# A change to a kernel

A Trainium2 kernel in raw Bass. Each change is traced through the code before it is run; then its result is given, and at the end why.

## The inputs

From the reference program:

~~~python
kernel_name = 'mk_gnn_resnorm_d1_gnn_r64_507f1e'
_drawn_inputs = setup_inputs
def setup_inputs(seed: int=0):
    np.random.seed(seed)
    _w = jnp.asarray
    def _rec_inputs():
        import jax
        import jax.numpy as jnp
        _gk = jax.random.key(seed)
        x = -0.0003713 + 1 * jax.random.normal(jax.random.fold_in(_gk, 1), (50000, 256), jnp.float32)
        src = jax.random.randint(jax.random.fold_in(_gk, 2), (12500,), 0, 50000, jnp.int32)
        dst = jnp.minimum((50000 * jax.random.uniform(jax.random.fold_in(_gk, 3), (12500,)) ** 2.0).astype(jnp.int32), 49999)
        _o = jnp.argsort(dst, stable=True)
        src = src[_o]
        dst = dst[_o]
        edge_type_8 = jax.random.randint(jax.random.fold_in(_gk, 12), (12500,), 0, 8, jnp.int32)
        return (x, src, dst, edge_type_8)
    x, src, dst, edge_type_8 = _rec_inputs()
    def _L0_gnn_setup():
        import jax, jax.numpy as jnp
        import numpy as np
        N_NODES = 50000
        N_EDGES = 12500
        IN_FEAT = 256
        OUT_FEAT = 256
        NUM_RELS = 8
        ALPHA = 0.5
        key = jax.random.key(seed)
        k1, k2, k3, k4, k5, k6 = jax.random.split(key, 6)
        x = jax.random.normal(k1, (N_NODES, IN_FEAT), dtype=jnp.float32)
        edge_index = jax.random.randint(k2, (2, N_EDGES), 0, N_NODES, dtype=jnp.int64)
        edge_type = jax.random.randint(k3, (N_EDGES,), 0, NUM_RELS, dtype=jnp.int64)
        gain = float(np.sqrt(2.0))
        lim_w = gain * float(np.sqrt(6.0 / (IN_FEAT + OUT_FEAT)))
        weight = jax.random.uniform(k4, (NUM_RELS, IN_FEAT, OUT_FEAT), dtype=jnp.float32, minval=-lim_w, maxval=lim_w)
        loop_weight = jax.random.uniform(k5, (IN_FEAT, OUT_FEAT), dtype=jnp.float32, minval=-lim_w, maxval=lim_w)
        h_bias = jnp.zeros((OUT_FEAT,), dtype=jnp.float32)
        return {'edge_index': edge_index, 'x': x, 'edge_type': edge_type, 'weight': weight, 'h_bias': h_bias, 'loop_weight': loop_weight}
    _L0_gnn_all = _L0_gnn_setup()
    _L0_gnn_in = {k: v for k, v in _L0_gnn_all.items() if k in ('weight', 'h_bias', 'loop_weight')}
    del _L0_gnn_all
    return {'x': x, 'src': src, 'dst': dst, 'edge_type_8': edge_type_8, 'L0_gnn_weight': _L0_gnn_in['weight'], 'L0_gnn_h_bias': _L0_gnn_in['h_bias'], 'L0_gnn_loop_weight': _L0_gnn_in['loop_weight']}
def setup_inputs(seed=0):
    import zlib
    import numpy as np
    out = dict(_drawn_inputs(seed))
    spreads = {'L0_gnn_h_bias': (0.0, 0.1)}
    factors = {}
    for name, (base, spread) in spreads.items():
        noise = np.random.default_rng([zlib.crc32(name.encode()), seed]).standard_normal(out[name].shape)
        drawn = base * np.exp(spread * noise) if base else spread * noise
        out[name] = jnp.asarray(drawn.astype(out[name].dtype))
    for name, factor in factors.items():
        out[name] = (out[name] * factor).astype(out[name].dtype)
    return out
~~~

## The kernel

This version passes the check below. Parts that the changes do not touch are left out, as marked.

~~~python
from contextlib import ExitStack
import numpy as np
import concourse.bass as bass
from concourse import mybir
ALU = mybir.AluOpType
ACT = mybir.ActivationFunctionType
F32 = mybir.dt.float32
F32R = mybir.dt.float32r
F16 = mybir.dt.float16
I32 = mybir.dt.int32
AX_X = mybir.AxisListType.X
P = 128
SKIP = 1 << 20
EPS = 1e-5
RUN = P - 1
XT_RING = 4
Y_RING = 6
BLOCK_RING = 4
ROWS_RING = 6
OUT_RING = 3
# ... lines 21 to 52 stand in the diff
    N, D = x.shape
    E = src.shape[0]
    R = weight.shape[0]
    KT = D // P
    C = float(np.float32(0.5) ** np.float32(0.5))
    EC = -(-E // P)
    EROWS, EREST = E // EC, E % EC
    MT = (E + R * (P - 1)) // P
    MPAIRS = -(-MT // 2)
    MTP = 2 * MPAIRS
    FT = -(-E // RUN)
    FTP = FT + FT % 2
    GROUPS = EC // GROUP
    assert GROUPS * GROUP == EC
    BROWS = 4 * P
    BLOCKS = -(-N // BROWS)
    LAST_P = (N - (BLOCKS - 1) * BROWS) // 4
    assert (BLOCKS - 1) * BROWS + 4 * LAST_P == N and KT == 2
    MAIN = 2 * BLOCKS
    COLS = 4 * BLOCKS
    slots = schedule(MAIN, MPAIRS, FT)
    PAIRS = MAIN + MPAIRS
# ... lines 75 to 81 stand in the diff
    LISTS_DONE = LISTS_AT + 6
    FGROUPS = -(-FT // 4)
    group_end = {f_at[min(4 * n + 3, FT - 1)]: n for n in range(FGROUPS)}
    def splits(q):
        return max(0, q - HOLD)
    bank, freed_by = [], []
# ... lines 88 to 95 left out
    WINDOWS = 10
    CHUNKS = FTP // WINDOWS
    assert CHUNKS * WINDOWS == FTP and CHUNKS % 2 == 0 and WINDOWS <= 4 * BLOCK_RING
    UNIT = 8
# ... lines 100 to 110 stand in the diff
    padded_dst = nc.dram_tensor("padded_dst", (KEYS,), I32).ap()
    with ExitStack() as ctx:
        def sb(name, shape, dt):
            return ctx.enter_context(nc.sbuf_tensor(name, shape, dt))
        def sem(name):
            return ctx.enter_context(nc.semaphore(name))
# ... lines 117 to 119 left out
        w_main = sb("w_main", [P, KT * D], F32)
        w_high = sb("w_high", [P, KT * D], F32R)
        w_low = sb("w_low", [P, KT * D], F32R)
        x_in = sb("x_in", [P, BLOCK_RING, 4, D], F32)
        y_out = sb("y_out", [P, BLOCK_RING, 4, D], F32)
# ... lines 125 to 132 left out
        ident = sb("ident", [P, P], F32)
        upper = sb("upper", [P, P], F32)
        ones = sb("ones", [P, P], F32)
        ones_r = sb("ones_r", [P, P], F32R)
        bias_high = sb("bias_high", [P, D], F32R)
        bias_b = sb("bias_b", [P, D], F32)
        bias_rows = sb("bias_rows", [P, 2 * D], F32R)
        src_at = sb("src_at", [P, MTP], I32)
        edge_at = sb("edge_at", [P, MTP], I32)
        fix_at = sb("fix_at", [P, FTP], I32)
# ... lines 143 to 153 stand in the diff
        fix_rstd = sb("fix_rstd", [P, 2, 4], F32)
# ... lines 155 to 158 left out
        zero = sb("zero", [P, 2 * D], F32)
# ... lines 160 to 170 left out
        lane_of = keys[:, :, :, :].rearrange("p a b d -> p (a b d)")[:, 0:GROUP * P].bitcast(F16).rearrange("p (c l) -> p c l", l=P)
        sort_space = gathered[:, :, :].rearrange("p a d -> p (a d)").bitcast(F16)
# ... lines 173 to 178 stand in the diff
        lo_of_last = same[:, :, :].rearrange("p a d -> p (a d)").bitcast(F16).rearrange("p (c l) -> p c l", l=P)
# ... lines 180 to 187 left out
        rel_f, pos_f, e1_f, dead, node_lo, node_hi = (scratch(EC) for _ in range(6))
# ... lines 189 to 196 left out
        lane_iota = scratch(P // 2).bitcast(F16)
# ... lines 198 to 206 left out
        w_mean = scratch(2 * KT)
        xt_ps = [ctx.enter_context(nc.psum_tensor(f"xt_ps{i}", [P, 2 * D], F32)) for i in range(2)]
        y_ps = [ctx.enter_context(nc.psum_tensor(f"y_ps{i}", [P, 2 * D], F32)) for i in range(Y_RING)]
# ... lines 210 to 214 left out
        bias_in = sem("bias_in")
        loop_in = sem("loop_in")
# ... lines 217 to 224 left out
        lo_built = sem("lo_built")
        columns_built = sem("columns_built")
        flag_grouped = sem("flag_grouped")
# ... lines 228 to 239 left out
        w_ready = sem("w_ready")
# ... lines 241 to 249 left out
        raw_moved = sem("raw_moved")
# ... lines 251 to 260 left out
        held_masked = sem("held_masked")
# ... lines 262 to 267 stand in the diff
        keys_filled = sem("keys_filled")
# ... lines 269 to 279 left out
        fix_scattered = [sem(f"fix_scattered{i}") for i in range(4)]
# ... lines 281 to 304 left out
        def wait(eng, s, value):
            if value > 0:
                eng.wait_ge(s, value)
# ... lines 308 to 311 left out
        def block_rows(table, b):
            return table[b * BROWS:b * BROWS + 4 * block_parts(b), :].rearrange("(p t) d -> p t d", t=4)
        def lane_mask(c):
            if c < 64:
                return lo_of[:, c, :]
            return lo_of_more[:, c - 64, :] if c < 96 else lo_of_last[:, c - 96, :]
# ... lines 318 to 321 left out
        def gathers_done(j):
            return 16 * sum(len(message_tiles(i)) for i in range(j % ROWS_RING, j + 1, ROWS_RING))
        def scatters_done(j):
            return 16 * sum(len(message_tiles(i)) for i in range(j % OUT_RING, j + 1, OUT_RING))
        def group_tiles(n):
            return range(4 * n, min(4 * n + 4, FT))
# ... lines 328 to 334 stand in the diff
            return y_ps[bank[q]][:, t * D:(t + 1) * D]
# ... lines 336 to 342 stand in the diff
        masks = [w_rel[:, b * WINDOWS * P:(b + 1) * WINDOWS * P].rearrange("p (j m) -> p j m", m=P) for b in range(2)]
# ... lines 344 to 359 stand in the diff
        block = ctx.enter_context(nc.Block())
        @block.sync
        def _(sp):
            def load_block(b):
# ... lines 364 to 373 stand in the diff
                sp.dma_start(tile[EROWS:EROWS + 1, 0:EREST], table[EROWS * EC:E].rearrange("(p c) -> p c", p=1)).then_inc(arrived, 16)
            sp.dma_start(w_main[:, :].rearrange("p (k n) -> p k n", k=KT), loop_weight.rearrange("(k p) n -> p k n", p=P)).then_inc(loop_in, 16)
            sp.dma_start(bias_b[:, :], bias.partition_broadcast(P)).then_inc(bias_in, 16)
            for b in range(BLOCK_RING):
                load_block(b)
            sp.dma_start(w_rel[:, :].rearrange("p (r k n) -> p r k n", r=R, k=KT), weight.rearrange("r (k p) n -> p r k n", p=P)).then_inc(rel_weights_in, 16)
# ... lines 380 to 390 left out
            sp.dma_start(message_rows[E + 1:MROWS, :].rearrange("(p t) d -> p (t d)", t=2), zero[0:pads // 2, :]).then_inc(pads_out, 16)
            sp.wait_ge(pads_out, 16 * (5 + (tail > whole)))
            windows = bass.AP(tensor=padded_dst.tensor, offset=0, ap=[[RUN, FTP], [1, P]])
            after = bass.AP(tensor=padded_dst.tensor, offset=1, ap=[[RUN, FTP], [1, P]])
            def load_keys(u):
                sp.dma_start(keys[:, u % 2, :, 1:P], padded_dst[u * UNIT * RUN + 1:(u + 1) * UNIT * RUN + 1].rearrange("(t k) -> t k", k=RUN).partition_broadcast(P)).then_inc(keys_loaded[u % 2], 16)
# ... lines 397 to 428 stand in the diff
            with sp.If(needs_repair(sp)):
                sp.wait_ge(repair_open, 1)
                with sp.Fori(0, FTP) as i:
                    sp.wait_ge(own_keys_used, i + 1)
                    past(sp, sp_past)
# ... lines 434 to 441 left out
        def _(pool):
# ... lines 443 to 481 left out
            def gather_fix(i):
                blocks = blocks_for(i) if i < EARLY else BLOCKS
                rows = min(N, blocks * BROWS)
                wait_stored(blocks)
                nc.gpsimd.indirect_dma_start(y_fix[:, i % FIX_RING, :], None, out[0:rows, :],
                                             bass.IndirectOffsetOnAxis(ap=fix_at[:, i:i + 1], axis=0),
                                             bounds_check=rows - 1, oob_is_err=False).then_inc(fix_gathered[(i // 4) % 4], 16)
            def scatter_fix(i):
                nc.gpsimd.indirect_dma_start(out, bass.IndirectOffsetOnAxis(ap=fix_at[:, i:i + 1], axis=0),
# ... lines 491 to 500 stand in the diff
            early_fix = 0
            for j in range(MPAIRS):
# ... lines 503 to 512 stand in the diff
                pool.wait_ge(message_moved, j + 1)
# ... lines 514 to 526 stand in the diff
                pool.wait_ge(scattered[j % OUT_RING], scatters_done(j))
# ... lines 528 to 542 left out
        def _(dve):
            steps = [0]
            def link(ins):
                steps[0] += 1
                ins.then_inc(dve_step, 1)
                dve.wait_ge(dve_step, steps[0])
# ... lines 549 to 573 left out
            link(nc.vector.tensor_tensor(node_hi[:, :], node_hi_i[:, :], node_i[:, :], ALU.add))
# ... lines 575 to 580 stand in the diff
            nc.vector.tensor_scalar(src_low[:, :], src_i[:, :], 1023, None, ALU.bitwise_and)
# ... lines 582 to 587 stand in the diff
            link(nc.vector.tensor_copy(tiles_f[:, :], tiles_i[:, :]))
            link(nc.vector.tensor_tensor_scan(incl[:, :], tiles_f[:, :], tiles_f[:, :], 0.0, ALU.add, ALU.max))
            link(nc.vector.tensor_tensor(start[:, :], incl[:, :], tiles_f[:, :], ALU.subtract))
            link(nc.vector.scalar_tensor_tensor(out=offset[:, :], in0=start[:, :], scalar=float(P), in1=prior[:, :], op0=ALU.mult, op1=ALU.subtract))
            link(nc.vector.scalar_tensor_tensor(out=count[:, :], in0=offset[:, :], scalar=-1.0, in1=misc_ps[:, 0:R], op0=ALU.add, op1=ALU.add))
# ... lines 593 to 600 left out
            def build_sort(k):
                cols = slice(k * GROUP, (k + 1) * GROUP)
                to = slice((k % 2) * GROUP, (k % 2 + 1) * GROUP)
                wait(dve, group_sorted, k - 1)
                nc.vector.tensor_tensor(one_tile[:, to, :], lane_iota[:, 0:MTP].unsqueeze(1).broadcast_to([P, GROUP, MTP]),
                                        tile_h[:, cols].unsqueeze(2).broadcast_to([P, GROUP, MTP]), ALU.is_equal).then_inc(tiles_marked, 1)
                nc.vector.tensor_tensor(lane_of[:, to, :], lane_iota[:, :].unsqueeze(1).broadcast_to([P, GROUP, P]),
                                        lane_h[:, cols].unsqueeze(2).broadcast_to([P, GROUP, P]), ALU.is_equal)
# ... lines 609 to 641 stand in the diff
            nc.vector.tensor_scalar(found_high[:, :], found[:, MTP:2 * MTP], 63, 10, ALU.bitwise_and, ALU.logical_shift_left)
            nc.vector.tensor_scalar(found_low[:, :], found[:, MTP:2 * MTP], 6, None, ALU.logical_shift_right)
            link(nc.vector.tensor_scalar(found_edge[:, :], found[:, 2 * MTP:3 * MTP], 4, None, ALU.logical_shift_left))
            nc.vector.tensor_tensor(src_at[:, :], found_high[:, :], found[:, 0:MTP], ALU.add).then_inc(list_ready, 1)
            link(nc.vector.tensor_tensor(found_edge[:, :], found_edge[:, :], found_low[:, :], ALU.add))
# ... lines 647 to 657 left out
            def low(q):
# ... lines 659 to 661 left out
                nc.vector.tensor_tensor(xt_low[:, q % XT_RING, :], xt_ps[q % 2][:, :], xt_high[:, q % XT_RING, :].bitcast(F32), ALU.subtract).then_inc(low_done, 1)
            def take_stats(m):
                b = m // 2
                wait(dve, moments, b - 3 - HELD)
                dve.wait_ge(product, m_at[m] + 1)
# ... lines 667 to 676 stand in the diff
                dve.wait_ge(stats_done, 2 * (b - HELD) + 2)
                for i in range(4):
                    last = nc.vector.bn_aggr(mean_var[:, slot, i, :], stats[:, slot, i, :])
                last.then_inc(moments, 1)
                dve.wait_ge(moments, b - HELD + 1)
                nc.vector.tensor_tensor(masked[:, slot, :], mean_var[:, slot, :, 1], no_edge[:, 4 * b:4 * b + 4], ALU.mult).then_inc(masked_ready, 1)
            def aggregate_held(b):
                slot = ln_slot(b)
                dve.wait_ge(held_stats, 2 * b + 2)
                for i in range(4):
                    last = nc.vector.bn_aggr(mean_var[:, slot, i, :], stats[:, slot, i, :])
                last.then_inc(held_moments, 1)
                dve.wait_ge(held_moments, b + 1)
                nc.vector.tensor_tensor(masked[:, slot, :], mean_var[:, slot, :, 1], no_edge[:, 4 * b:4 * b + 4], ALU.mult).then_inc(held_masked, 1)
            def reciprocals(b):
                dve.wait_ge(std_ready, b - HELD + 1)
                wait(dve, normed, 2 * (b - HELD - 3))
# ... lines 694 to 699 stand in the diff
                    dve.wait_ge(keys_filled, i // UNIT + 1)
                wait(dve, f_product, i - WINDOW_RING + 1)
                nc.vector.tensor_scalar(same[:, i % WINDOW_RING, :], keys[:, (i // UNIT) % 2, i % UNIT, :], row_key[:, i:i + 1], None, ALU.is_equal).then_inc(same_built, 1)
            def add_rows(i):
                dve.wait_ge(fix_gathered[(i // 4) % 4], fix_gathers(i // 4))
# ... lines 705 to 708 left out
            def fix_take_stats(i):
                dve.wait_ge(f_summed, i + 1)
                n = i // 4
                nc.vector.bn_stats(fix_stats[:, n % 2, i % 4, :], y_fix[:, i % FIX_RING, :]).then_inc(f_stats, 1)
            def fix_aggregate(n):
                dve.wait_ge(f_stats, group_tiles(n)[-1] + 1)
                for k in range(len(group_tiles(n))):
                    last = nc.vector.bn_aggr(fix_mean_var[:, n % 2, k, :], fix_stats[:, n % 2, k, :])
# ... lines 717 to 752 left out
            low(HOLD)
            low(HOLD + 1)
            dve.wait_ge(flag_grouped, GROUPS)
            nc.vector.tensor_copy(column_f[:, :], flag_ps).then_inc(flags_ready, 1)
            dve.wait_ge(flags_ready, 1)
# ... lines 758 to 797 stand in the diff
                nc.vector.tensor_copy(edge_key[:, :], row_key[:, :]).then_inc(edge_key_ready, 1)
# ... lines 799 to 803 left out
                with dve.Fori(0, FTP) as i:
# ... lines 805 to 820 left out
                    with dve.Fori(0, CHUNKS // 2) as c:
                        for half in range(2):
                            dve.wait_ge(chunk_used, i * CHUNKS + c * 2 + half + 1)
                            past(dve, dve_past)
                            for k in range(WINDOWS):
                                last = nc.vector.tensor_scalar(masks[half][:, k, :], own_keys, edge_key[:, bass.ds((c * 2 + half) * WINDOWS + k, 1)], None, ALU.is_equal)
# ... lines 827 to 842 left out
        def _(act):
            def copy_xt(q):
# ... lines 845 to 853 left out
                nc.scalar.activation(to, xt_ps[q % 2][:, :], ACT.Copy).then_inc(copied, 1)
            def flag_group(k):
                wait(act, flag_grouped, k - 1)
                for c, slot in group_columns(k):
                    last = nc.scalar.activation(column_of[:, slot, :], column_f[:, :], ACT.Sign, bias=node_hi[:, c:c + 1])
# ... lines 859 to 866 stand in the diff
                nc.scalar.activation(w_rel_high[:, at_part], w_rel[:, at_part], ACT.Copy).then_inc(rel_high, 1)
            def deviation(b):
                slot = ln_slot(b)
                act.wait_ge(masked_ready, b - HELD + 1)
                nc.scalar.activation(std[:, slot, :], masked[:, slot, :], ACT.Sqrt, bias=eps[:, 0:1]).then_inc(std_ready, 1)
            def deviation_held(b):
                slot = ln_slot(b)
                act.wait_ge(held_masked, b + 1)
                nc.scalar.activation(std[:, slot, :], masked[:, slot, :], ACT.Sqrt, bias=eps[:, 0:1]).then_inc(held_std, 1)
            def norm(m):
                b = m // 2
                act.wait_ge(scale_ready, b - HELD + 1)
                if m % 2 == 0:
                    act.wait_ge(stored[b % BLOCK_RING], 16 * (b // BLOCK_RING))
                for t in range(2):
# ... lines 882 to 893 stand in the diff
                if j >= OUT_RING:
                    act.wait_ge(scattered[j % OUT_RING], scatters_done(j - OUT_RING))
                slot = j % OUT_RING
                nc.scalar.activation(message_out[:, 2 * slot:2 * slot + 2, :], y_ps[bank[q]][:, :].rearrange("p (t d) -> p t d", t=2),
                                     ACT.Copy, scale=C).then_inc(message_moved, 1)
# ... lines 899 to 904 left out
            def fill_keys(u):
                act.wait_ge(keys_loaded[u % 2], 16 * (u // 2 + 1))
                nc.scalar.activation(keys[:, u % 2, :, 0], keys[:, u % 2, :, RUN], ACT.Copy).then_inc(keys_filled, 1)
# ... lines 908 to 917 left out
            nc.scalar.activation(raw_scale[:, :], zero[:, 0:1], ACT.Sqrt, bias=eps[:, 0:1]).then_inc(scale_made, 1)
# ... lines 919 to 921 left out
            startup(flag_group, lambda k: None, raw_move, 1)
# ... lines 923 to 954 stand in the diff
                    act.wait_ge(repair_turned, i + 1)
                    past(act, act_past)
                    nc.scalar.activation(repair_xt[:, 0:D], xt_ps[0][:, 0:D], ACT.Copy).then_inc(repair_copied, 1)
# ... lines 958 to 964 left out
        def _(pe):
            def turn(q):
                if q >= PAIRS:
                    return
                kind, n, _ = slots[q]
# ... lines 970 to 980 left out
                for t in range(2):
                    for k in range(KT):
                        at_column = t * D + k * P
                        last = nc.tensor.transpose(xt_ps[q % 2][:, at_column:at_column + parts], rows[t][:, k * P:(k + 1) * P], ident[0:parts, 0:parts])
# ... lines 985 to 993 left out
            def multiply(q, offsets):
# ... lines 995 to 1008 left out
                for t in range(2):
# ... lines 1010 to 1013 left out
                    for k in range(KT):
                        first, end = kind == "g" and k == 0, k == KT - 1 and (kind == "g" or t == 1)
                        high, low = xt_high[:, q % XT_RING, :], xt_low[:, q % XT_RING, :]
                        ws = slice(k * D, (k + 1) * D)
                        if held:
                            last = part(xt_full[:, q % OUT_RING, :], w_main[:, ws], k, False, end)
# ... lines 1020 to 1026 left out
                        last = part(high, w_h[:, ws], k, False, end)
                last.then_inc(product, 1)
            def fix(i):
                pe.wait_ge(message_loaded[i % WINDOW_RING], 16 * (i // WINDOW_RING + 1))
                pe.wait_ge(same_built, i + 1)
                wait(pe, carried, i)
                if i < 2:
                    wait_freed(f_freed_by[i])
                wait(pe, f_summed, i - 1)
# ... lines 1036 to 1042 stand in the diff
            def sort_group(k):
                pe.wait_ge(masks_sorted, k + 1)
                for c, slot in group_columns(k):
                    last = nc.tensor.matmul(sorted_ps, lane_of[:, slot, :], tile_of[:, slot, :, :].rearrange("p v m -> p (v m)"), start=c == 0, stop=c == EC - 1)
                last.then_inc(group_sorted, 1)
# ... lines 1048 to 1057 left out
            nc.tensor.matmul(misc_ps[:, R:2 * R], ones[:, :], count[:, :], start=True, stop=True).then_inc(counts_summed, 1)
# ... lines 1059 to 1068 stand in the diff
                        pe.wait_ge(rel_split, 8)
# ... lines 1070 to 1075 stand in the diff
                    nc.tensor.transpose(misc_ps[:, 256:256 + FTP], key_at[0:FTP, :], ident[0:FTP, 0:FTP])
                    pe.wait_ge(disorder_ready, 1)
                    nc.tensor.matmul(misc_ps[:, 384:385], ones[0:FTP, :], disorder[0:FTP, :], start=True, stop=True).then_inc(keys_turned, 1)
            with pe.If(needs_repair(pe)):
                pe.wait_ge(repair_open, 1)
                pe.sem_inc(chunk_used, 2)
                with pe.Fori(0, FTP) as i:
                    pe.wait_ge(repair_gathered, 16 * i + 16)
                    past(pe, pe_past)
                    for k in range(KT):
                        last = nc.tensor.transpose(xt_ps[0][:, k * P:(k + 1) * P], gathered[:, 0, k * P:(k + 1) * P], ident[:, :])
# ... lines 1087 to 1092 left out
                    with pe.Fori(0, CHUNKS // 2) as c:
                        for half in range(2):
# ... lines 1095 to 1097 left out
                            for k in range(WINDOWS):
                                last = nc.tensor.matmul(to, masks[half][:, k, :], message_chunk[half][:, k, :], start=False, stop=False)
# ... lines 1100 to 1102 left out
def kernel(**inputs):
# ... lines 1104 to 1107 left out
    for name in _INS:
        a = np.ascontiguousarray(inputs[name])
        arrays[f"in_{name}"] = a
        args.append(nc.dram_tensor(f"in_{name}", a.shape, mybir.dt.from_np(a.dtype), kind="ExternalInput").ap())
    args.append(nc.dram_tensor("out_rows", inputs["x"].shape, F32, kind="ExternalOutput").ap())
# ... lines 1113 to 1115 left out
~~~

## The check

Each version is built for the chip and then run in the instruction-level simulator with its race detector on. The run must end, and the outputs must be finite and agree with the reference within bounds. A version can fail by a data race, a semaphore race, a deadlock, NaN or inf, wrong values, a read of memory that it has not written, or a refusal by the build. The simulator fills memory that was never written with NaN and refuses most reads of bytes that still belong to an earlier tile.

## Change 1, to the kernel above

~~~diff
--- before.py
+++ after.py
@@ -21,32 +21,34 @@
 FIX_RING = 16
 WINDOW_RING = 8
 GROUP = 7
-HOLD = 8
-PAUSE = 8
-TAIL = 8
+HOLD = 28
+LEAD = 4
+MIXED = 74
+PAUSE = 6
+TAIL = 7
 STORE_LATE = 6
+POOL_LANES = 8
 def schedule(mains, messages, fixes):
-    slots = [("m", m, None) for m in range(HOLD + 6)]
-    m = HOLD + 6
-    with_f = fixes - TAIL
-    blocks = (mains - m - PAUSE - with_f) // 2
+    slots = [("m", m, ()) for m in range(HOLD + LEAD)]
+    m = HOLD + LEAD
     done = 0
     for g in range(messages):
-        slots.append(("g", g, None))
-        while done < (g + 1) * blocks // messages:
-            slots += [("m", m, None), ("m", m + 1, None)]
+        slots.append(("g", g, ()))
+        while done < (g + 1) * (MIXED // 2) // messages:
+            slots += [("m", m, ()), ("m", m + 1, ())]
             m += 2
             done += 1
-    while m < mains - with_f:
-        slots.append(("m", m, None))
+    for _ in range(PAUSE):
+        slots.append(("m", m, ()))
         m += 1
-    f = 0
+    f, rest, first = 0, mains - m, m
     while m < mains:
-        slots.append(("m", m, f))
+        until = (m + 1 - first) * (fixes - TAIL) // rest
+        slots.append(("m", m, tuple(range(f, until))))
+        f = until
         m += 1
-        f += 1
     while f < fixes:
-        slots.append(("-", None, f))
+        slots.append(("-", None, (f,)))
         f += 1
     return slots
 def gnn_layernorm_kernel(nc, x, src, dst, rel, weight, bias, loop_weight, out):
@@ -75,7 +77,7 @@
     assert all(slots[q][0] != "-" for q in range(PAIRS))
     m_at = {n: q for q, (k, n, _) in enumerate(slots) if k == "m"}
     g_at = {n: q for q, (k, n, _) in enumerate(slots) if k == "g"}
-    f_at = {f: q for q, (_, _, f) in enumerate(slots) if f is not None}
+    f_at = {f: q for q, (_, _, fs) in enumerate(slots) for f in fs}
     block_end = {m_at[2 * b + 1]: b for b in range(BLOCKS)}
     HELD = HOLD // 2
     LISTS_AT = HOLD + 4
@@ -100,11 +102,12 @@
     UNITS = -(-FTP // UNIT)
     KEYS = 1 + UNITS * UNIT * RUN + 1
     MROWS = FTP * RUN + 1
-    AHEAD = 12
+    AHEAD = 8
+    late_at = {g_at[4 + 3 * b]: b for b in range(HELD)}
     def blocks_for(i):
-        s = g_at[MPAIRS - ROWS_RING + i // 2] - 8 if i < AHEAD else f_at[4 * (i // 4) - AHEAD + 3] - 4
+        s = g_at[MPAIRS - 4 + i // 2] - 5 if i < AHEAD else g_at[MPAIRS - 1] - 3 if i < AHEAD + 4 else f_at[4 * (i // 4) - 9] - 3
         return max(b + 1 for e, b in block_end.items() if e <= s)
-    EARLY = FT - 5
+    EARLY = (FT - TAIL) // 4 * 4
     EARLY_STEP = BROWS * (blocks_for(EARLY - 1) - blocks_for(AHEAD - 1)) // (EARLY - AHEAD)
     EARLY_ROW = min(BROWS * blocks_for(i) - EARLY_STEP * i for i in range(EARLY))
     message_rows = nc.dram_tensor("message_rows", (MROWS, D), F32).ap()
@@ -143,11 +146,11 @@
         row_key = sb("row_key", [P, FTP], F32)
         w_offset = sb("w_offset", [1, MTP], I32)
         no_edge = sb("no_edge", [P, COLS], F32)
-        stats = sb("stats", [P, 8, 4, 6], F32)
-        mean_var = sb("mean_var", [P, 8, 4, 2], F32)
-        masked = sb("masked", [P, 8, 4], F32)
-        std = sb("std", [P, 8, 4], F32)
-        rstd = sb("rstd", [P, 8, 4], F32)
+        stats = sb("stats", [P, 6, 4, 6], F32)
+        mean_var = sb("mean_var", [P, 6, 4, 2], F32)
+        masked = sb("masked", [P, 6, 4], F32)
+        std = sb("std", [P, 6, 4], F32)
+        rstd = sb("rstd", [P, 6, 4], F32)
         fix_stats = sb("fix_stats", [P, 2, 4, 6], F32)
         fix_mean_var = sb("fix_mean_var", [P, 2, 4, 2], F32)
         fix_std = sb("fix_std", [P, 2, 4], F32)
@@ -173,6 +176,7 @@
         tile_of = sort_space[:, 0:2 * GROUP * FIELDS * MTP].rearrange("p (c v m) -> p c v m", v=FIELDS, m=MTP)
         one_tile = sort_space[:, 2 * GROUP * FIELDS * MTP:2 * GROUP * (FIELDS + 1) * MTP].rearrange("p (c m) -> p c m", m=MTP)
         column_of = sb("column_of", [P, 2 * GROUP, COLS + 2], F16)
+        late = column_of[:, :, :].rearrange("p c j -> p (c j)")[:, 0:4 * BROWS * D // P].bitcast(F32).rearrange("p (b t d) -> p b t d", t=4, d=D)
         xt_full = message_out[:, :, :].rearrange("p (a t) d -> p a (t d)", t=2)
         lo_of = y_fix[:, :, :].rearrange("p a d -> p (a d)")[:, 0:32 * P].bitcast(F16).rearrange("p (c l) -> p c l", l=P)
         lo_of_more = message_in[:, :, :].rearrange("p a d -> p (a d)").bitcast(F16).rearrange("p (c l) -> p c l", l=P)
@@ -262,6 +266,9 @@
         held_std = sem("held_std")
         held_scale = sem("held_scale")
         held_normed = sem("held_normed")
+        late_loaded = [sem(f"late_loaded{i}") for i in range(2)]
+        late_stored = [sem(f"late_stored{i}") for i in range(2)]
+        lo_built_pool = sem("lo_built_pool")
         stored = [sem(f"stored{i}") for i in range(BLOCK_RING)]
         message_loaded = [sem(f"message_loaded{i}") for i in range(WINDOW_RING)]
         keys_loaded = [sem(f"keys_loaded{i}") for i in range(2)]
@@ -328,7 +335,7 @@
         def fix_gathers(n):
             return 16 * sum(len(group_tiles(i)) for i in range(n % 4, n + 1, 4))
         def ln_slot(b):
-            return 4 + b if b < HELD else b % 4
+            return 4 + b % 2 if b < HELD else b % 4
         def y_tile(m, t):
             return y_out[:, (m // 2) % BLOCK_RING, 2 * (m % 2) + t, :]
         def product_tile(q, t):
@@ -336,7 +343,7 @@
         def f_tile(i):
             return y_ps[4 + i % 2][:, 0:D]
         def at_slot(s):
-            return slots[s] if 0 <= s < len(slots) else ("-", None, None)
+            return slots[s] if 0 <= s < len(slots) else ("-", None, ())
         PART = R * KT * D // 8
         WINDOWS_AT = g_at[MPAIRS - 1] + 6
         message_chunk = [buffer[:, :, :, :].rearrange("p b t d -> p (b t) d") for buffer in (x_in, y_out)]
@@ -344,16 +351,14 @@
         repair_y = y_fix[:, 0, :]
         repair_xt = xt_full[:, 0, :]
         def startup(step_f, step_s, step_m, late):
-            sorts = 0
-            for k in range(GROUPS):
-                step_f(k)
-                while sorts < GROUPS and 2.5 + 4 * sorts < 4.9 * (k - 3):
-                    step_s(sorts)
-                    sorts += 1
-                if 0 <= k - late - 2 < HOLD:
-                    step_m(k - late - 2)
-            for k in range(sorts, GROUPS):
-                step_s(k)
+            for k in range(GROUPS + 4):
+                if k < GROUPS:
+                    step_f(k)
+                if 2 <= k < GROUPS + 2:
+                    step_s(k - 2)
+                for m in range(2 * (k - 1 - late), 2 * (k - late)):
+                    if 0 <= m < HOLD:
+                        step_m(m)
         def needs_repair(eng):
             eng.wait_ge(flag_ready, 1)
             return eng.value_load(repair_flag[0:1, 0:1], min_val=0, max_val=1 << 20) > 0
@@ -364,10 +369,18 @@
                 sp.dma_start(x_in[0:block_parts(b), b % BLOCK_RING, :, :], block_rows(x, b)).then_inc(x_loaded[b % BLOCK_RING], 16)
             def store_block(b):
                 if b < HELD:
-                    sp.wait_ge(held_normed, 2 * b + 2)
+                    sp.wait_ge(raw_moved, 2 * b + 2)
                 else:
                     sp.wait_ge(normed, 2 * (b - HELD) + 2)
                 sp.dma_start(block_rows(out, b), y_out[0:block_parts(b), b % BLOCK_RING, :, :]).then_inc(stored[b % BLOCK_RING], 16)
+            def load_late(b):
+                if b >= 2:
+                    sp.wait_ge(late_stored[b % 2], 16 * (b // 2))
+                sp.wait_ge(stored[b % BLOCK_RING], 16 * (b // BLOCK_RING + 1))
+                sp.dma_start(late[:, b % 2, :, :], block_rows(out, b)).then_inc(late_loaded[b % 2], 16)
+            def store_late(b):
+                sp.wait_ge(held_normed, 2 * b + 2)
+                sp.dma_start(block_rows(out, b), late[:, b % 2, :, :]).then_inc(late_stored[b % 2], 16)
             sp.wait_ge(dve_consts, 4)
             for tile, table, arrived in ((rel_i, rel, rel_in), (dst_i, dst, dst_in), (src_i, src, src_in)):
                 sp.dma_start(tile[0:EROWS, :], table[0:EROWS * EC].rearrange("(p c) -> p c", c=EC)).then_inc(arrived, 16)
@@ -397,32 +410,39 @@
             def load_window(i):
                 sp.dma_start(message_in[:, i % WINDOW_RING, :], message_rows[i * RUN:i * RUN + P, :]).then_inc(message_loaded[i % WINDOW_RING], 16)
             for s in range(len(slots) + STORE_LATE):
-                kind, n, f = at_slot(s)
+                kind, n, fs = at_slot(s)
                 if kind == "m" and n % 2 and n // 2 + BLOCK_RING < BLOCKS:
                     sp.wait_ge(turned, s + 1)
                     load_block(n // 2 + BLOCK_RING)
-                if 2 * HOLD - 2 <= s < 3 * HOLD - 2 and s % 2 == 0:
-                    store_block((s - 2 * HOLD + 2) // 2)
+                if s < HOLD + 5 and s >= 5 and s % 2:
+                    store_block((s - 5) // 2)
                 if s - STORE_LATE in block_end and s - STORE_LATE >= HOLD:
                     store_block(block_end[s - STORE_LATE])
-                if s == HOLD:
+                if s == HOLD + 2:
+                    sp.wait_ge(flag_grouped, GROUPS)
                     sp.wait_ge(group_sorted, GROUPS)
                     sp.dma_start(key_i[0:FTP, :], windows).then_inc(keys_in, 16)
                     sp.dma_start(next_i[0:FTP, :], after).then_inc(keys_in, 16)
                     for u in range(2):
                         load_keys(u)
+                if s - 7 in late_at:
+                    store_late(late_at[s - 7])
+                if s + 4 in late_at:
+                    load_late(late_at[s + 4])
                 if s == WINDOWS_AT:
                     for j in range(MPAIRS - OUT_RING, MPAIRS):
                         sp.wait_ge(scattered[j % OUT_RING], scatters_done(j))
                     for i in range(6):
                         load_window(i)
-                if f is not None:
+                for f in fs:
                     if f + 6 < FT:
                         wait(sp, f_product, f - 1)
                         load_window(f + 6)
                     if f % UNIT == UNIT - 1 and f // UNIT + 2 < UNITS:
                         sp.wait_ge(same_built, f + 1)
                         load_keys(f // UNIT + 2)
+            for i in range(2):
+                sp.wait_ge(late_stored[i], 16 * ((HELD - 1 - i) // 2 + 1))
             for i in range(BLOCK_RING):
                 sp.wait_ge(stored[i], 16 * ((BLOCKS - 1 - i) // BLOCK_RING + 1))
             message_windows = bass.AP(tensor=message_rows.tensor, offset=0, ap=[[RUN * D, FTP], [D, P], [1, D]])
@@ -491,10 +511,10 @@
                                              y_fix[:, i % FIX_RING, :], None,
                                              bounds_check=N - 1, oob_is_err=False).then_inc(fix_scattered[(i // 4) % 4], 16)
             pool.wait_ge(nodes_ready, 2)
-            for k in range(GROUPS):
+            for k in range(POOL_LANES, GROUPS):
                 for c in range(k * GROUP, (k + 1) * GROUP):
                     last = nc.gpsimd.tensor_scalar(lane_mask(c), lane_iota[:, :], node_lo[:, c:c + 1], None, ALU.is_equal)
-                last.then_inc(lo_built, 1)
+                last.then_inc(lo_built_pool, 1)
             pool.wait_ge(list_ready, 2)
             for j in range(ROWS_RING):
                 gather(j)
@@ -503,10 +523,12 @@
                 if j + ROWS_RING < MPAIRS:
                     pool.wait_ge(turned, g_at[j] + 1)
                     gather(j + ROWS_RING)
-                else:
+                if j >= MPAIRS - 4:
                     if early_fix == 0:
                         pool.wait_ge(fix_lists_ready, 2)
                         pool.wait_ge(flags_ready, 2)
+                        for i in range(2):
+                            pool.wait_ge(late_stored[i], 16 * ((HELD - 1 - i) // 2 + 1))
                     for i in range(early_fix, early_fix + 2):
                         gather_fix(i)
                     early_fix += 2
@@ -514,13 +536,13 @@
                 scatter(j)
             assert early_fix == AHEAD
             for n in range(FGROUPS):
+                for i in group_tiles(n + 2):
+                    if i == 4 * (n + 2) and n >= 2:
+                        pool.wait_ge(fix_scattered[(n - 2) % 4], fix_gathers(n - 2))
+                    gather_fix(i)
                 for i in group_tiles(n):
                     pool.wait_ge(f_normed, i + 1)
                     scatter_fix(i)
-                for i in group_tiles(n + 3):
-                    if i == 4 * (n + 3) and n >= 1:
-                        pool.wait_ge(fix_scattered[(n - 1) % 4], fix_gathers(n - 1))
-                    gather_fix(i)
             for n in range(FGROUPS - 4, FGROUPS):
                 pool.wait_ge(fix_scattered[n % 4], fix_gathers(n))
             for j in range(MPAIRS - OUT_RING, MPAIRS):
@@ -575,6 +597,28 @@
             nc.vector.tensor_copy(node_lo[:, :], lo_i[:, :]).then_inc(nodes_ready, 1)
             nc.vector.tensor_scalar(node_hi[:, :], node_hi[:, :], -1.0, 0.5, ALU.mult, ALU.add).then_inc(nodes_ready, 1)
             dve.wait_ge(nodes_ready, 2)
+            dve.wait_ge(loop_in, 16)
+            dve.wait_ge(bias_in, 16)
+            link(nc.vector.tensor_scalar(w_main[:, :], w_main[:, :], C, None, ALU.mult))
+            for k in range(KT):
+                d = w_main[:, k * D + k * P:k * D + k * P + P]
+                link(nc.vector.tensor_tensor(d, d, ident[:, :], ALU.add))
+            wm = w_main[:, :].rearrange("p (k n) -> p k n", k=KT)
+            nc.vector.tensor_reduce(w_mean[:, 0:KT], wm, AX_X, ALU.add)
+            link(nc.vector.tensor_reduce(w_mean[:, KT:KT + 1], bias_b[:, :], AX_X, ALU.add))
+            link(nc.vector.tensor_scalar(w_mean[:, 0:KT + 1], w_mean[:, 0:KT + 1], 1.0 / D, None, ALU.mult))
+            for k in range(KT):
+                d = w_main[:, k * D:(k + 1) * D]
+                nc.vector.tensor_scalar(d, d, w_mean[:, k:k + 1], None, ALU.subtract)
+            nc.vector.tensor_copy(bias_rows[:, :], zero[:, :])
+            nc.vector.tensor_copy(ones_r[:, :], ones[:, :])
+            link(nc.vector.tensor_scalar(bias_b[:, :], bias_b[:, :], w_mean[:, KT:KT + 1], None, ALU.subtract))
+            nc.vector.tensor_copy(bias_rows[0:1, :].rearrange("p (t d) -> p t d", t=2), bias_b[0:1, :].unsqueeze(1).broadcast_to([1, 2, D]))
+            nc.vector.tensor_copy(bias_high[:, :], bias_b[:, :])
+            link(nc.vector.tensor_copy(w_high[:, :], w_main[:, :]))
+            nc.vector.tensor_tensor(bias_rows[32:33, :].rearrange("p (t d) -> p t d", t=2), bias_b[32:33, :].unsqueeze(1).broadcast_to([1, 2, D]),
+                                    bias_high[32:33, :].bitcast(F32).unsqueeze(1).broadcast_to([1, 2, D]), ALU.subtract).then_inc(w_ready, 1)
+            nc.vector.tensor_tensor(w_low[:, :], w_main[:, :], w_high[:, :].bitcast(F32), ALU.subtract).then_inc(w_ready, 1)
             link(nc.vector.tensor_tensor_scan(running[:, :], onehot[:, :], onehot[:, :], 0.0, ALU.add, ALU.max))
             nc.vector.tensor_copy(prior[:, 1:R], rn[:, 0:R - 1, EC - 1])
             dve.wait_ge(src_in, 32)
@@ -582,6 +626,12 @@
             link(nc.vector.tensor_scalar(src_high[:, :], src_i[:, :], 10, None, ALU.logical_shift_right))
             nc.vector.tensor_copy(fields[:, :, 0], src_low[:, :])
             nc.vector.tensor_tensor(fields[:, :, 1], src_high[:, :], edge_low[:, :], ALU.add)
+            def build_lanes(k):
+                for c in range(k * GROUP, (k + 1) * GROUP):
+                    last = nc.vector.tensor_scalar(lane_mask(c), lane_iota[:, :], node_lo[:, c:c + 1], None, ALU.is_equal)
+                last.then_inc(lo_built, 1)
+            for k in range(2):
+                build_lanes(k)
             dve.wait_ge(counts_summed, 1)
             link(nc.vector.tensor_scalar(tot_i[:, :], misc_ps[:, R:2 * R], float(P - 1), None, ALU.add))
             link(nc.vector.tensor_scalar(tiles_i[:, :], tot_i[:, :], 7, None, ALU.logical_shift_right))
@@ -609,33 +659,10 @@
                 dve.wait_ge(tiles_marked, k + 1)
                 nc.vector.tensor_tensor(tile_of[:, to, :, :], one_tile[:, to, :].unsqueeze(2).broadcast_to([P, GROUP, FIELDS, MTP]),
                                         fields[:, cols, :].unsqueeze(3).broadcast_to([P, GROUP, FIELDS, MTP]), ALU.mult).then_inc(masks_sorted, 1)
-            def prepare_weights():
-                dve.wait_ge(loop_in, 16)
-                dve.wait_ge(bias_in, 16)
-                link(nc.vector.tensor_scalar(w_main[:, :], w_main[:, :], C, None, ALU.mult))
-                for k in range(KT):
-                    d = w_main[:, k * D + k * P:k * D + k * P + P]
-                    link(nc.vector.tensor_tensor(d, d, ident[:, :], ALU.add))
-                wm = w_main[:, :].rearrange("p (k n) -> p k n", k=KT)
-                nc.vector.tensor_reduce(w_mean[:, 0:KT], wm, AX_X, ALU.add)
-                link(nc.vector.tensor_reduce(w_mean[:, KT:KT + 1], bias_b[:, :], AX_X, ALU.add))
-                link(nc.vector.tensor_scalar(w_mean[:, 0:KT + 1], w_mean[:, 0:KT + 1], 1.0 / D, None, ALU.mult))
-                for k in range(KT):
-                    d = w_main[:, k * D:(k + 1) * D]
-                    nc.vector.tensor_scalar(d, d, w_mean[:, k:k + 1], None, ALU.subtract)
-                nc.vector.tensor_copy(bias_rows[:, :], zero[:, :])
-                nc.vector.tensor_copy(ones_r[:, :], ones[:, :])
-                link(nc.vector.tensor_scalar(bias_b[:, :], bias_b[:, :], w_mean[:, KT:KT + 1], None, ALU.subtract))
-                nc.vector.tensor_copy(bias_rows[0:1, :].rearrange("p (t d) -> p t d", t=2), bias_b[0:1, :].unsqueeze(1).broadcast_to([1, 2, D]))
-                nc.vector.tensor_copy(bias_high[:, :], bias_b[:, :])
-                link(nc.vector.tensor_copy(w_high[:, :], w_main[:, :]))
-                nc.vector.tensor_tensor(bias_rows[32:33, :].rearrange("p (t d) -> p t d", t=2), bias_b[32:33, :].unsqueeze(1).broadcast_to([1, 2, D]),
-                                        bias_high[32:33, :].bitcast(F32).unsqueeze(1).broadcast_to([1, 2, D]), ALU.subtract).then_inc(w_ready, 1)
-                nc.vector.tensor_tensor(w_low[:, :], w_main[:, :], w_high[:, :].bitcast(F32), ALU.subtract).then_inc(w_ready, 1)
             for k in range(GROUPS):
                 build_sort(k)
-                if k == 1:
-                    prepare_weights()
+                if k + 2 < POOL_LANES:
+                    build_lanes(k + 2)
             nc.vector.tensor_copy(iota_f[:, :], iota_i[:, :])
             dve.wait_ge(group_sorted, GROUPS)
             link(nc.vector.tensor_copy(found[:, :], sorted_ps))
@@ -667,10 +694,11 @@
                 for t in range(2):
                     last = nc.vector.bn_stats(stats[:, ln_slot(b), 2 * (m % 2) + t, :], product_tile(m_at[m], t))
                 last.then_inc(stats_done, 1)
-            def take_held_stats(m):
-                dve.wait_ge(raw_moved, m + 1)
-                for t in range(2):
-                    last = nc.vector.bn_stats(stats[:, ln_slot(m // 2), 2 * (m % 2) + t, :], y_tile(m, t))
+            def take_held_stats(b, half):
+                if half == 0:
+                    dve.wait_ge(late_loaded[b % 2], 16 * (b // 2 + 1))
+                for t in range(2 * half, 2 * half + 2):
+                    last = nc.vector.bn_stats(stats[:, ln_slot(b), t, :], late[:, b % 2, t, :])
                 last.then_inc(held_stats, 1)
             def aggregate(b):
                 slot = ln_slot(b)
@@ -694,6 +722,7 @@
                 nc.vector.reciprocal(rstd[:, ln_slot(b), :], std[:, ln_slot(b), :]).then_inc(scale_ready, 1)
             def reciprocals_held(b):
                 dve.wait_ge(held_std, b + 1)
+                wait(dve, held_normed, 2 * (b - 1))
                 nc.vector.reciprocal(rstd[:, ln_slot(b), :], std[:, ln_slot(b), :]).then_inc(held_scale, 1)
             def same_keys(i):
                 if i == 0 or i % UNIT == 0:
@@ -758,40 +787,40 @@
             link(nc.vector.tensor_tensor(edges_diff[:, :], column_f[:, 1:COLS + 1], column_f[:, 0:COLS], ALU.subtract))
             nc.vector.tensor_scalar(no_edge[:, :], edges_diff[:, :], 0.5, None, ALU.is_lt).then_inc(flags_ready, 1)
             dve.wait_ge(flags_ready, 2)
-            take_held_stats(0)
-            take_held_stats(1)
             dve.wait_ge(scale_made, 1)
             for s in range(HOLD, len(slots) + 6):
-                kind, n, f = at_slot(s)
-                kind_before, before, f_before = at_slot(s - 1)
-                if s < 2 * HOLD and s % 2 == 0:
-                    aggregate_held((s - HOLD) // 2)
-                if s < 2 * HOLD and s % 2 == 1:
-                    reciprocals_held((s - HOLD) // 2)
+                kind, n, fs = at_slot(s)
+                kind_before, before, fs_before = at_slot(s - 1)
                 if s - 2 in block_end and s - 2 >= HOLD:
                     reciprocals(block_end[s - 2])
+                if s - 2 in late_at:
+                    reciprocals_held(late_at[s - 2])
                 if s - 3 in group_end:
                     fix_reciprocals(group_end[s - 3])
                 low(s + 2)
-                if s < 2 * HOLD - 2:
-                    take_held_stats(s - HOLD + 2)
                 if kind_before == "m" and s > HOLD:
                     take_stats(before)
                 if s - 3 in group_end:
                     fix_shifts(group_end[s - 3])
                 if s - 1 in block_end and s > HOLD:
                     aggregate(block_end[s - 1])
-                if f_before is not None:
-                    fix_take_stats(f_before)
+                for f in fs_before:
+                    fix_take_stats(f)
                 if s - 1 in group_end:
                     fix_aggregate(group_end[s - 1])
-                if f is not None:
+                for f in fs:
                     add_rows(f)
                 if s == f_at[0] - 3:
                     for i in range(3):
                         same_keys(i)
-                if f is not None and f + 3 < FT:
-                    same_keys(f + 3)
+                for f in fs:
+                    if f + 3 < FT:
+                        same_keys(f + 3)
+                if s in late_at:
+                    take_held_stats(late_at[s], 0)
+                if s - 1 in late_at:
+                    take_held_stats(late_at[s - 1], 1)
+                    aggregate_held(late_at[s - 1])
                 prepare_lists(s - LISTS_AT)
             with dve.If(needs_repair(dve)):
                 dve.wait_ge(repair_open, 1)
@@ -859,8 +888,11 @@
                 last.then_inc(columns_built, 1)
             def raw_move(m):
                 copy_xt(m + 2)
+                b = m // 2
                 act.wait_ge(product, m + 1)
-                nc.scalar.activation(y_out[:, m // 2, 2 * (m % 2):2 * (m % 2) + 2, :], y_ps[bank[m]][:, :].rearrange("p (t d) -> p t d", t=2), ACT.Copy).then_inc(raw_moved, 1)
+                if m % 2 == 0:
+                    wait(act, stored[b % BLOCK_RING], 16 * (b // BLOCK_RING))
+                nc.scalar.activation(y_out[:, b % BLOCK_RING, 2 * (m % 2):2 * (m % 2) + 2, :], y_ps[bank[m]][:, :].rearrange("p (t d) -> p t d", t=2), ACT.Copy).then_inc(raw_moved, 1)
             def split_high(k):
                 act.wait_ge(rel_weights_in, 16)
                 at_part = slice(k * PART, (k + 1) * PART)
@@ -882,12 +914,11 @@
                     i = 2 * (m % 2) + t
                     last = nc.scalar.activation(y_tile(m, t), product_tile(m_at[m], t), ACT.Copy, scale=rstd[:, ln_slot(b), i:i + 1])
                 last.then_inc(normed, 1)
-            def norm_held(m):
-                b = m // 2
+            def norm_held(b, half):
                 act.wait_ge(held_scale, b + 1)
-                for t in range(2):
-                    i = 2 * (m % 2) + t
-                    last = nc.scalar.activation(y_tile(m, t), y_tile(m, t), ACT.Copy, scale=rstd[:, ln_slot(b), i:i + 1])
+                for t in range(2 * half, 2 * half + 2):
+                    y = late[:, b % 2, t, :]
+                    last = nc.scalar.activation(y, y, ACT.Copy, scale=rstd[:, ln_slot(b), t:t + 1])
                 last.then_inc(held_normed, 1)
             def move_message(q, j):
                 act.wait_ge(product, q + 1)
@@ -923,32 +954,33 @@
             for k in range(8):
                 split_high(k)
             for s in range(HOLD, len(slots) + 8):
-                kind, n, f = at_slot(s)
-                if s < 2 * HOLD and s % 2 == 1:
-                    deviation_held((s - HOLD) // 2)
+                kind, n, fs = at_slot(s)
                 if s - 2 in block_end and s - 2 >= HOLD:
                     deviation(block_end[s - 2])
+                if s - 2 in late_at:
+                    deviation_held(late_at[s - 2])
                 if s - 2 in group_end:
                     fix_deviation(group_end[s - 2])
                 copy_xt(s + 2)
-                if f is not None:
+                for f in fs:
                     carry(f)
-                if HOLD + 2 <= s < 2 * HOLD + 2:
-                    norm_held(s - HOLD - 2)
                 if s - 2 in block_end and s - 2 >= HOLD:
                     norm(2 * block_end[s - 2])
                 if s - 3 in block_end and s - 3 >= HOLD:
                     norm(2 * block_end[s - 3] + 1)
                 if at_slot(s - 1)[0] == "g":
                     move_message(s - 1, at_slot(s - 1)[1])
-                for late in (3, 4):
-                    if s - late in group_end:
-                        for i in list(group_tiles(group_end[s - late]))[2 * (late - 3):2 * (late - 2)]:
+                for after in (3, 4):
+                    if s - after in late_at:
+                        norm_held(late_at[s - after], after - 3)
+                    if s - after in group_end:
+                        for i in list(group_tiles(group_end[s - after]))[2 * (after - 3):2 * (after - 2)]:
                             fix_norm(i)
                 if s == f_at[0] - 5:
                     fill_keys(0)
-                if f is not None and f % UNIT == 2 and f // UNIT + 1 < UNITS and (f // UNIT + 1) * UNIT < FT:
-                    fill_keys(f // UNIT + 1)
+                for f in fs:
+                    if f % UNIT == 2 and (f // UNIT + 1) * UNIT < FT:
+                        fill_keys(f // UNIT + 1)
             with act.If(needs_repair(act)):
                 act.wait_ge(repair_open, 1)
                 with act.Fori(0, FTP) as i:
@@ -1036,7 +1068,10 @@
                 nc.tensor.matmul(f_tile(i), same[:, i % WINDOW_RING, :], message_in[:, i % WINDOW_RING, :], start=True, stop=True).then_inc(f_product, 1)
             def flag_group(k):
                 pe.wait_ge(columns_built, k + 1)
-                pe.wait_ge(lo_built, k + 1)
+                if k < POOL_LANES:
+                    pe.wait_ge(lo_built, k + 1)
+                else:
+                    pe.wait_ge(lo_built_pool, k - POOL_LANES + 1)
                 for c, slot in group_columns(k):
                     last = nc.tensor.matmul(flag_ps, lane_mask(c), column_of[:, slot, :], start=c == 0, stop=c == EC - 1)
                 last.then_inc(flag_grouped, 1)
@@ -1059,10 +1094,10 @@
             startup(flag_group, sort_group, first_pair, 0)
             pe.wait_ge(offsets_ready, 1)
             for s in range(HOLD, len(slots)):
-                kind, n, f = slots[s]
+                kind, n, fs = slots[s]
                 turn(s + 2)
-                if f is not None:
-                    fix(f)
+                if fs:
+                    fix(fs[0])
                 offsets = None
                 if kind == "g":
                     if n == 0:
@@ -1070,6 +1105,8 @@
                     offsets = [pe.value_load(w_offset[0:1, 2 * n + t:2 * n + t + 1], min_val=0, max_val=(R - 1) * KT * D) for t in range(2)]
                 if kind != "-":
                     multiply(s, offsets)
+                for f in fs[1:]:
+                    fix(f)
                 if s == LISTS_AT + 2:
                     pe.wait_ge(keys_ready, 1)
                     nc.tensor.transpose(misc_ps[:, 128:128 + FTP], key_f[0:FTP, :], ident[0:FTP, 0:FTP])
~~~

### Trace

1. The hunks in order.
- Constants and `schedule`: HOLD 28, LEAD 4, MIXED 74, PAUSE 6, TAIL 7; a slot now carries a tuple of fixes.
- `f_at` is built from tuples. `late_at` is new. AHEAD is 8; `blocks_for` and EARLY change.
- stats, mean_var, masked, std and rstd go from 8 to 6 slots; `ln_slot` of a held block is `4 + b % 2`.
- `late` is a view of column_of; semaphores late_loaded, late_stored and lo_built_pool are added.
- `startup` is re-interleaved.
- Sync: held blocks are stored raw, reloaded into `late` and stored again.
- Pool builds lane masks 8..13 only; fix gathers run two groups ahead and wait on late_stored.
- DVE: weights are prepared earlier, lanes 0..7 are built here, held stats come from `late`, and the loops go over `fs`.
- ACT: raw_move waits on `stored`, norm_held works on `late`, fill_keys loops over `fs`.
- PE: flag_group picks between two semaphores; the first fix goes before multiply, the others after.

2. Sizes. E=12500 gives EC=98, GROUPS=14, MT=105, MPAIRS=53, FT=99, FTP=100. N=50000 gives BLOCKS=98, MAIN=196. HELD=14.

3. Schedule by hand. Slots 0..31 are mains. Then come 53 messages with 37 main pairs (m reaches 106), then 6 pause mains (m=112). The rest is 84 mains carrying `(m + 1 - first) * 92 // 84` fixes: the first main gives f0, the 11th gives f10 and f11, and the last (m=195) ends at 92. The last main's index is 32+53+74+6+83 = 248. Slots 249..255 hold f92..f98, one each. PAIRS=249, so the assertion on "-" holds.

4. Does `late` fit in column_of? The buffer has 14*394 = 5516 halves and the view takes 4096, which is 2*4*256 floats. Old readers are PE flag groups. The first load_late is at s = g_at[4]-4 = 36, after `sp.wait_ge(flag_grouped, GROUPS)` at s=30. Closed by that wait.

5. Is the `late` ring of two safe? load_late(b) waits `late_stored[b % 2]` for 16*(b//2), which counts the stores of b-2 and before. That store is issued at late_at[b-2]+7, and the load at late_at[b]-4. Three messages span at least 7 slots, so late_at[b] is at least 14 past late_at[b-2], and the store precedes the load in sync's program. The out rows are read only after `stored[b % BLOCK_RING]` reaches 16*(b//4+1). No cycle here.

6. Held slots 4 and 5: can b overwrite b-2? `reciprocals_held` waits `held_normed` for 2*(b-1), so rstd is free. masked is rewritten after DVE waited held_std for b-2, which ACT raises after reading masked. In order.

7. Raw stores. Sync stores block (s-5)//2 for odd s from 5 to 31, blocks 0..13. raw_move(8) waits stored[0] for 16; store 0 is issued at s=5 after turned 6, which needs nothing from main 8. Block 14's norm waits stored[2] for 48, meaning blocks 2, 6 and 10. Satisfiable.

8. Startup. At trip k PE runs flag_group(k), sort_group(k-2) and mains 2k-2, 2k-1; ACT runs columns k and moves 2k-4, 2k-3. Main 2k-2 needs the copy made by raw_move(2k-4) in ACT's trip k, which needs only PE's trip k-1. DVE's build_lanes(k) follows build_sort(k-2), which waits group_sorted k-3; PE's trip k-2 has run sort groups up to k-4, so k-3 have finished. lo_built counts to 8, lo_built_pool to 6, matching `k - POOL_LANES + 1`. No cycle. What fills lane_iota is in lines left out.

9. Weight preparation moved up: its waits on loop_in and bias_in went with it, and those loads are issued before any store. `ident` and `zero` have writers in lines left out.

10. Early fix gathers. At j=49 Pool waits late_stored for 112 each; block 13's late store is at sync step g_at[43]+7, and ACT's norm for it is earlier still. All message gathers were issued by j=46. Tiles 0 and 1 need blocks ending by g_at[49]-5, stored by sync step g_at[49]+1. No dependence on scatter 49 appears.

11. Middle of the fix phase. Group n+2 is gathered after group n-1 is scattered. For n=1, tiles 12..15 follow f_normed 4, raised at ACT seven slots past the first fix slot, while add_rows(12) is at eleven past. y_fix reuse is guarded by `fix_scattered[(n - 2) % 4]`. In order.

12. Can the first gather that needs all blocks be met? EARLY = (99-7)//4*4 = 92, so tile 92 takes `blocks ... else BLOCKS` = 98 and calls `wait_stored(98)`. Its body is left out, but the gather covers all 50000 rows, so block 97 must be stored before it.

13. Block 97 ends at m=195, slot 248. Its store waits `normed` for 2*(97-14)+2 = 168. norm(194) waits `scale_ready` for 97-14+1 = 84. Only `reciprocals(97)` makes that 84th increment, called by DVE under `if s - 2 in block_end`, at s=250.

14. DVE at s=249 comes first. There kind is "-" and fs=(92,). The iteration runs take_stats(195), aggregate(97), then `for f in fs: add_rows(f)`. add_rows(92) begins with `dve.wait_ge(fix_gathered[(i // 4) % 4], fix_gathers(i // 4))`: semaphore 3, groups 3, 7, 11, 15, 19, 23, value 16*24 = 384. That includes tiles 92..95, all needing block 97.

15. The loop: DVE at s=249 waits for gather 92; Pool's gather waits for block 97's store; sync waits for normed; ACT waits for scale_ready 84; the reciprocal is behind the waiting DVE instruction in its own stream. Does anything else raise scale_ready? The held reciprocals raise held_scale, a different semaphore. Could earlier gathers fill 384? Group 23 must supply the last 64, so no.

16. Check against the old numbers: TAIL=8 put f91 at L+1 and f92 at L+2, where L is the last main. At L+2 `reciprocals(block_end[s - 2])` stands at the top of the iteration, ahead of add_rows(92). The old kernel escapes by one slot; the new TAIL=7 puts f92 at L+1, where the reciprocal has not been issued.

17. Remaining places: PE's fix order keeps f order within a slot; the ACT loop variable is renamed `after`, so `late` still names the buffer there.

18. Weighing. Nothing found earlier breaks a rule, though several helper bodies are unseen. The cycle at slot 249 does not depend on timing and rests on printed lines, save for wait_stored doing what its argument says. The forecast is a run that stalls with DVE waiting on fix_gathered[3].

Verdict before the run: it deadlocks (chance of passing: 6 in 100).

### Result

The version deadlocked.

~~~text
DeadlockException: Deadlock detected!
simulate(): machine quiescent with 9 timeline(s) still parked — deadlock:
  Core 0: PL waits for SP, SP waits for ACT, ACT waits for DVE, DVE waits for PL.
  The program has branches, so an instruction said to be still to come may never run.
  Core 0: PL is stuck at I-2302 (EventSemaphore, just before kernel.py:506): stored1 (Sem170) is 384 and must be >= 400. SP I-746 (DMACopy, kernel.py:375) would add 16, but SP is stuck at it.
  Core 0: SP is stuck at I-746 (DMACopy, kernel.py:375): normed (Sem157) is 166 and must be >= 168. ACT I-8677 (Activation, kernel.py:915) would add 1, but comes 2 instructions after I-8675, where ACT is stuck; 1 more instruction would add to it.
  Core 0: ACT is stuck at I-8675 (EventSemaphore, just before kernel.py:915): scale_ready (Sem156) is 83 and must be >= 84. DVE I-5846 (Reciprocal, kernel.py:722) would add 1, but comes 4 instructions after I-5840, where DVE is stuck.
  Core 0: DVE is stuck at I-5840 (EventSemaphore, just before kernel.py:737): fix_gathered3 (Sem190) is 320 and must be >= 384. PL I-2305 (DMACopy, kernel.py:506) would add 16, but comes 2 instructions after I-2302, where PL is stuck; 3 more instructions would add to it.
  Core 0: PE is stuck at I-17307 (Matmult, kernel.py:1068): f_summed (Sem191) is 92 and must be >= 93. DVE I-5841 (TensorScalarPtr, kernel.py:737) would add 1, but comes 1 instruction after I-5840, where DVE is stuck; 6 more instructions would add to it.
~~~

## Trying a fix

Steps 12 to 16 found this cycle. At kernel.py:737 DVE waits for fix_gathered3 at 384 (it is 320); PL needs stored1 at 400, SP normed at 168, ACT scale_ready at 84, behind DVE. `TAIL = 7` set it off; tile 92 must sit at L+2 or later, and EARLY must stay 92.

~~~diff
--- before.py
+++ after.py
@@ -26,5 +26,5 @@
 MIXED = 74
 PAUSE = 6
-TAIL = 7
+TAIL = 8
 STORE_LATE = 6
 POOL_LANES = 8
@@ -108,5 +108,5 @@
         s = g_at[MPAIRS - 4 + i // 2] - 5 if i < AHEAD else g_at[MPAIRS - 1] - 3 if i < AHEAD + 4 else f_at[4 * (i // 4) - 9] - 3
         return max(b + 1 for e, b in block_end.items() if e <= s)
-    EARLY = (FT - TAIL) // 4 * 4
+    EARLY = -(-(FT - TAIL + 1) // 4) * 4
     EARLY_STEP = BROWS * (blocks_for(EARLY - 1) - blocks_for(AHEAD - 1)) // (EARLY - AHEAD)
     EARLY_ROW = min(BROWS * blocks_for(i) - EARLY_STEP * i for i in range(EARLY))
~~~

With TAIL 8 the mains carry f0 to f90, f91 stands at slot 249 and f92 at 250, where `reciprocals(97)` precedes `add_rows(92)`. The new EARLY formula gives 92, so tiles 88 to 91 still avoid block 97. PE's fix of f93 needs only the rows of f91, so ACT reaches its last norm. New risk: double-fix slots move, with f11 and f12 now sharing one, and the final stores and the code after them have not yet run. Chance of passing: 83 in 100.

The patched version passed the check.

The run confirms the cure in the simulator; the patched version was not run on a chip. No order beyond need is added; `TAIL = 7` is given up, so f91 follows the last main. The cause's "EARLY must stay 92" is too strong: the first kernel passed with 94 and f92 at L+2. The forecast's "needs only the rows of f91" is false: `fix` also waits on carried and same_built. Setting EARLY to 96 is another place, untested.

## Why change 1 failed

The rule is program order within one engine: a wait cannot be met by an instruction that hangs on a later one of the same stream. It comes from the code and the message. Before the change the reciprocal opened the iteration in which the first such add stood. A chip would hang too: the Trainium skill's hang-debugging page lists unsatisfiable semaphore waits as a cause (not run).

The trace in hindsight. Steps 12 to 15 decided it, and they hold. Step 16's comparison with `TAIL=8` also holds: old tiles 94 and 95 needed all blocks, and add_rows(92) waited on their whole group, two slots past the last main. Step 12 rested on the unseen body of `wait_stored`; the message's wait on stored1 confirms that it demands block 97. Steps 8 and 9 left writers of lane_iota, ident and zero unseen; the patched version's pass settles those for the simulator.

To carry over. When a change shifts a software-pipelined schedule, check at its tail whether an engine waits on a result that needs an instruction issued later in that engine's own stream; here a tail shorter by one slot closed the cycle.
